# A change to a kernel

A Trainium2 kernel in raw Bass. Each change is traced through the code before it is run; then its result is given, and at the end why.

## The inputs

From the reference program:

~~~python
kernel_name = 'mk_pixart_seq_d2_seqx_r4_b3f794'
~~~

The reference program's inputs, by name, type and shape:

~~~text
x: float32 [2, 1024, 256]
cond_1024: float32 [2, 256]
ctx_1024: float32 [2, 154, 256]
L0_xcond_ln_gamma: float32 [256]
L0_xcond_ln_beta: float32 [256]
L0_xcond_Wq: float32 [256, 256]
L0_xcond_Wk: float32 [256, 256]
L0_xcond_Wv: float32 [256, 256]
L0_xcond_router_W: float32 [768, 3]
L0_xcond_router_b: float32 [3]
L0_xcond_e_w1: float32 [3, 768, 512]
L0_xcond_e_b1: float32 [3, 512]
L0_xcond_e_w2: float32 [3, 512, 256]
L0_xcond_e_b2: float32 [3, 256]
L0_xcond_gate_w1: float32 [768, 256]
L0_xcond_gate_b1: float32 [256]
L0_xcond_gate_w2: float32 [256, 256]
L0_xcond_gate_b2: float32 [256]
L0_xcond_out_w: float32 [256, 256]
L0_xcond_out_b: float32 [256]
L1_xcond_Wq: float32 [256, 256]
L1_xcond_bq: float32 [256]
L1_xcond_Wkv: float32 [256, 512]
L1_xcond_bkv: float32 [512]
L1_xcond_Wp: float32 [256, 256]
L1_xcond_bp: float32 [256]
L1_xcond_Wss_q: float32 [256, 512]
L1_xcond_bss_q: float32 [512]
L1_xcond_Wss_kv: float32 [256, 512]
L1_xcond_bss_kv: float32 [512]
~~~

## The kernel

This version passes the check below. Parts that the changes do not touch are left out, as marked.

~~~python
from contextlib import ExitStack
import concourse.bass as bass
from concourse import mybir
F32 = mybir.dt.float32
F32R = mybir.dt.float32r
ALU = mybir.AluOpType
ACT = mybir.ActivationFunctionType
AX = mybir.AxisListType
P = 128
BATCH, SEQ, D, CTX = 2, 1024, 256, 154
KC = D // P
TILE = 256
NSUB = TILE // P
TPB = SEQ // TILE
NT = BATCH * TPB
TAIL = CTX - P
EXPERTS, RH = 3, 512
ZCOLS = D + EXPERTS * RH
UCOLS = 256
NU = ZCOLS // UCOLS
HEADS, DH = 16, D // 16
PAIRS = HEADS // 2
GROUPS = HEADS // 4
PACKS = GROUPS // 2
STACK = 96
# ... lines 26 to 32 left out
SLOTS = 6
URING = 3
MRING = 3
MODS = 4
LAST = NT - 1
# ... lines 38 to 42 left out
C_VEC = 151
# ... lines 44 to 46 left out
C_RW = C_VEC + 26
C_RB = C_RW + 18
# ... lines 49 to 69 left out
def packed(np, v):
    rows = lambda w: w.reshape(-1, P, w.shape[-1]).transpose(1, 0, 2)
    columns = lambda w: w.reshape(-1, P).T
# ... lines 73 to 78 left out
    hidden = np.concatenate([v["L0_xcond_gate_w1"]] + [v["L0_xcond_e_w1"][e] for e in range(EXPERTS)], axis=1)
# ... lines 80 to 93 left out
    proj = v["L1_xcond_Wp"].reshape(HEADS, DH, D)[heads].reshape(PACKS, 2, 4, DH, D).transpose(2, 1, 3, 0, 4)
# ... lines 95 to 98 left out
    bias = np.concatenate([v["L0_xcond_gate_b1"], v["L0_xcond_e_b1"].reshape(-1)])
# ... lines 100 to 106 left out
STEPS = {
    "tensor": {
# ... lines 109 to 117 left out
        "keyx": ["t"],
        "key": ["k", "v", "vt"],
        "bias2": ["m"],
# ... lines 121 to 127 stand in the diff
        "query": ["q"],
        "most": ["s"],
# ... lines 130 to 164 left out
    "vector": {
# ... lines 166 to 177 left out
        "key": ["k", "kh", "kl", "v", "vt"],
        "ln": ["var"],
# ... lines 180 to 185 stand in the diff
        "evac": ["o"],
        "res": ["u", "x"],
        "qn": ["var", "shift"],
# ... lines 189 to 199 left out
    "gpsimd": {
# ... lines 201 to 203 left out
        "split": ["l"],
        "keyn": ["rstd", "xh"],
# ... lines 206 to 211 stand in the diff
        "sel": ["s"],
        "zero": ["h", "l0", "l1"],
        "bias": ["x"],
# ... lines 215 to 241 left out
LOOP = 2 * NU
AGAIN = TPB - 1
# ... lines 244 to 250 stand in the diff
    "score": (32, 32.1, 32.1, 32.7, 33.5, 33.7, 34.2, 34.3, 34.3, 35.4, 35.5, 35.6),
    "value": (33.88, 34.18, 35.92, 35.93), "raw": (35.5, 36.9), "sum": 36.4, "sums": (38.1, 47.7),
    "out": (38.34, 56.69), "outl": (43.37, 97.85), "bias": 26.2, "proj": 43.6, "last": (16, 59.3), "reload": 45.3, "init": 5.2,
}
PLAN_OF = {
    0: {
        "most": (21.92, 23.13, 24.17, 24.59, 25.33, 27.11, 27.44, 28.14), "qlow": 19.3, "query": 19.9, "qn": 17.5,
# ... lines 258 to 264 stand in the diff
    },
    3: {
# ... lines 267 to 271 left out
    6: {
        "init": 6.5, "score": (30.5, 30.6, 30.6, 31.3, 31.4, 31.6, 31.9, 31.9, 31.9, 32.5, 32.6, 33),
        "raw": (34.4, 34.5), "proj": 47.7, "most": (21.9, 22, 24.8, 25.8, 26.5, 27.3, 27.4, 28),
        "value": (31.83, 31.84, 34.15, 34.75), "norm": 1.79, "stack": (16.3, 16.7, 21.5, 21.9),
    },
    7: {
# ... lines 278 to 296 stand in the diff
def schedule():
    table = []
    def place(slot, *keys):
        for key in keys:
            table.append((slot, key))
# ... lines 302 to 306 left out
    for name in ("ln", "silu", "group", "gsplit", "setup2", "bias1", "cb", "bq"):
        place(SETUP[name], (name, 0))
    for u in range(NU):
# ... lines 310 to 316 stand in the diff
    place(SETUP["ck"], ("ck", 1))
    for i in range(MODS):
        place(SETUP["mod"][i], ("mod", i))
# ... lines 320 to 328 left out
    for t in range(NT):
        at = FIRST + LOOP * t
        for u in range(NU):
# ... lines 332 to 336 left out
            elif u % 2 == 0:
                place(begin + plan(t, "p"), ("evac", t, u // 2))
            if t == AGAIN:
# ... lines 340 to 346 stand in the diff
        if t >= PLAIN:
            place(at + plan(t, "init"), ("init", t))
        for r in range(GROUPS):
# ... lines 350 to 364 left out
        place(at + plan(t, "proj"), ("proj" if t < LAST else "lead", t))
        if t == LAST:
            for i in range(2):
# ... lines 368 to 373 stand in the diff
    def delay(key):
        return delays.get(f"{key[0]}_last" if key[1] == LAST else key[0], delays.get(key[0], 0.0))
    placed = [(slot + delay(key), key) for slot, key in schedule()]
    placed.sort(key=lambda item: item[0])
# ... lines 378 to 391 left out
def build(nc, a, out):
    with ExitStack() as ctx:
# ... lines 394 to 398 left out
        O = psum("token_bank", [P, 512])
        H = psum("head_bank", [P, 512])
        S = psum("score_banks", [P, MRING, 512])
# ... lines 402 to 404 left out
        at = [(nc.sbuf_base + 63) // 64 * 64]
        def put(name, shape, dt=F32, offset=None):
            size = 4
            for n in shape[1:]:
                size *= n
            o = at[0] if offset is None else offset
            if offset is None:
                at[0] += (size + 31) // 32 * 32
            return nc.alloc_sbuf_tensor_at(name, shape, dt, offset=o)
        def run(start, parts):
            made = []
            for name, shape, dt in parts:
                made.append(put(name, shape, dt, offset=start))
                size = 4
                for n in shape[1:]:
                    size *= n
                start += (size + 31) // 32 * 32
            return made + [start]
        CN = put("constants", [P, NCONST])
        ident = CN[:, C_ID:C_ID + P]
        GAM, BET, BQ0, BK = (CN[:, C_VEC + i:C_VEC + i + KC] for i in (V_GAMMA, V_BETA, V_BQ, V_BK))
        CO = CN[:, C_VEC + V_COND:C_VEC + V_COND + BATCH * KC].rearrange("p (b k) -> p k b", k=KC)
        B2T = CN[:, C_VEC + V_B2:C_VEC + V_B2 + EXPERTS * KC].rearrange("p (e k) -> p k e", k=KC)
        BSS = CN[:, C_VEC + V_BSS:C_VEC + V_BSS + 8]
        RW = CN[:, C_RW:C_RW + 18].rearrange("p (k e) -> p k e", e=EXPERTS)
        RB = CN[:, C_RB:C_RB + EXPERTS]
# ... lines 431 to 442 left out
        WQl = put("query_w_low", [P, KC, D], F32R)
# ... lines 444 to 450 stand in the diff
        VA = [put(f"head_values{b}", [P, HEADS, 2 * DH]) for b in range(BATCH)]
        VT = [put(f"head_values_tail{b}", [P, HEADS, 2 * DH]) for b in range(BATCH)]
# ... lines 453 to 458 left out
        BQ = put("query_bias", [P, KC, BATCH])
# ... lines 460 to 467 left out
        TC = put("condition_tanh", [P, KC, BATCH])
        ST2 = put("stats2", [P, 2, 6])
# ... lines 470 to 476 stand in the diff
        MX = put("head_maxima", [P, NSUB, HEADS])
        WSS = put("modulation_w_raw", [P, 2, KC, 2 * D], offset=at[0] + 2 * 4 * NSUB * D)
        X = put("tokens", [P, SLOTS, NSUB, D])
# ... lines 480 to 490 stand in the diff
        FW0, FW1, OW, used1 = run(keys1_at, [
            ("context_and_value_w", [P, KC * 160 + KC * D], F32), ("context_and_key_w", [P, KC * 160 + KC * D], F32),
            ("out_w_raw", [P, KC, D], F32)])
# ... lines 494 to 500 stand in the diff
        G = put("gate", [P, NSUB, D])
        high_at = at[0]
# ... lines 503 to 506 left out
        PTh = put("probs_T_high", [P, 2, TILE], F32R)
        PTl = put("probs_T_low", [P, 2, TILE], F32R)
        PTD = put("probs_T_tail", [P, 2, TILE], F32R)
        EB = put("exps", [P, NSUB, CTX], offset=at[0])
        xhat_at = at[0]
# ... lines 512 to 526 stand in the diff
                               (name + "outs_low", [P, PACKS, TILE], F32R), (name + "outs_packed", [P, PACKS, TILE], F32)])
        SD, AH, AL, PK, _ = out_buffers(exps_at, "")
        SDL, AHL, ALL, PKL, _ = out_buffers(weights_at, "last_")
# ... lines 530 to 538 left out
        NMS, SELT, SELB, after = run(weights_at + 2 * 4 * KC * ZCOLS + 4 * ZCOLS, [
            ("max_halves", [MROWS, 2, TILE], F32R), ("head_rows_of_tails", [MROWS, PAIRS // 2, P], F32R), ("head_rows", [MROWS, PAIRS], F32R)])
# ... lines 541 to 544 left out
        XH2, KX, K1, after = run(R1, [("x_hat2", [P, 2, D], F32), ("ctx_mod_T", [P, KC, 224], F32),
                                      ("keys1", [P, KC, KCOLS], F32)])
        keep = R1 + 3 * 4 * KC * TILE
        assert after <= keep
        KMH, KML, VTM, after = run(keep, [("keys1_high", [P, KC, 2, CTX], F32R), ("keys1_low", [P, KC, 2, CTX], F32R),
                                          ("tail_values", [P, D], F32)])
# ... lines 551 to 562 stand in the diff
        PP = put("pair_rows", [KROWS, 2, CTX], F32R)
        BX = put("expert_bias", [P, 2, D], offset=bias_at)
        BX3 = put("expert_bias3", [P, D], offset=columns_at)
        steps_of = {}
        def step_sem(engine, stage):
            made = sem(f"{engine}_{stage}")
# ... lines 569 to 575 stand in the diff
        (scalar_cv, scalar_ck, scalar_fold, scalar_gsplit, scalar_unit, scalar_vw, scalar_vt, scalar_w2,
         scalar_silu, scalar_split, scalar_keyx, scalar_bias2, scalar_norm, scalar_low, scalar_att,
         scalar_route, scalar_logit, scalar_z, scalar_h, scalar_gate, scalar_xhat, scalar_qx, scalar_query,
         scalar_row, scalar_score, scalar_raw, scalar_out) = (
# ... lines 580 to 591 stand in the diff
        fold_loaded = [sem(f"fold{u}_loaded") for u in range(1, NU)]
        gate_w_loaded = sem("gate_w_loaded")
# ... lines 594 to 617 left out
        def upto(semaphore, key, step):
            names = steps_of[id(semaphore)]
            return instance(key) * len(names) + names.index(step) + 1
        ring_of = ring_users()
        class Count:
            n = 0
            def one(self):
                self.n += 1
                return 1
# ... lines 627 to 678 left out
        def _(sp):
# ... lines 680 to 758 left out
            def row(key):
# ... lines 760 to 763 left out
                high, low, rows = row_source(t, h)
# ... lines 765 to 769 left out
            def unstack(key):
                sp.wait_ge(gpsimd_zero, upto(gpsimd_zero, key, "l1"))
                for r in range(GROUPS):
                    rows = slice(32 * r, 32 * r + 32)
# ... lines 774 to 778 left out
            def proj(key):
# ... lines 780 to 793 left out
                    sp.wait_ge(tensor_key, upto(tensor_key, ("key", 1), "vt"))
# ... lines 795 to 804 left out
        def _(act):
            def setup(key):
                act.dma_start(BR[:, :], a["hidden_bias"]).then_inc(hidden_bias_loaded, 16)
            def silu(key):
                act.wait_ge(small_loaded, 16)
                nc.scalar.activation(TC[:, :, :], CO[:, :, :], ACT.Tanh, scale=0.5).then_inc(scalar_silu, 1)
            def context_v(key):
                b = key[1]
# ... lines 813 to 819 stand in the diff
                act.wait_ge(tensor_ck, upto(tensor_ck, key, "k"))
                if b:
                    act.wait_ge(tensor_fold, upto(tensor_fold, ("fold", 0), "A"))
                nc.scalar.copy(KTT[:, :, 0:CTX], S[:, 1, 0:320].rearrange("p (k n) -> p k n", k=KC)[:, :, 0:CTX]).then_inc(scalar_ck, 1)
            def fold(key):
                b = key[1]
                act.wait_ge(tensor_fold, upto(tensor_fold, key, "A"))
# ... lines 827 to 854 left out
            def split(key):
# ... lines 856 to 858 left out
            def expert_bias(key):
# ... lines 860 to 867 left out
            def keyx(key):
# ... lines 869 to 878 left out
            def norm(key):
# ... lines 880 to 905 left out
            def logit(key):
                t = key[1]
                act.wait_ge(vector_logit, upto(vector_logit, key, "s"))
                for s in range(NSUB):
                    last = nc.scalar.activation(PR[:, t % 2, s, :], LG[:, s, :], ACT.Exp, bias=RT[:, 0, s:s + 1],
                                                accum_out=RT[:, 1, s:s + 1])
                last.then_inc(scalar_logit, 1)
# ... lines 913 to 955 left out
            def query(key):
# ... lines 957 to 964 left out
                for f in range(KC):
                    nc.scalar.activation(QH[:, f, :], H[:, TILE * f:TILE * f + TILE], ACT.Identity,
                                         bias=BQ[:, f, b:b + 1]).then_inc(scalar_query, 1)
            def row(key):
                t, h = key[1:]
                act.wait_ge(tensor_row, upto(tensor_row, key, "m"))
                high, _, rows = row_source(t, h)
# ... lines 972 to 979 left out
                    act.wait_ge(tensor_value, upto(tensor_value, ("value", t, (w - ERING) // 3), "v"))
                elif t == LAST:
                    act.wait_ge(tensor_value, upto(tensor_value, ("value", NEXT, GROUPS - 1), "v"))
                elif t:
                    act.wait_ge(tensor_proj, upto(tensor_proj, ("proj", t - 1), "o"))
# ... lines 985 to 988 left out
                act.wait_ge(tensor_value, upto(tensor_value, ("value", t, 2 * h + 1), "v"))
# ... lines 990 to 1008 left out
        def _(dve):
            v = nc.vector
            results = Count()
            def statistics(own_sem, key, chunks, stats, mean_var, source):
                for s, rows in chunks:
                    v.bn_stats(stats[0:rows, s, :], source(s)[0:rows, :]).then_inc(vector_results, results.one())
                dve.wait_ge(vector_results, results.n)
                for s, rows in chunks:
                    v.bn_aggr(mean_var[0:rows, s, :], stats[0:rows, s, :]).then_inc(vector_results, results.one())
                dve.wait_ge(vector_results, results.n)
                v.tensor_scalar(mean_var[:, :, 1], mean_var[:, :, 1], EPS, None, ALU.add).then_inc(own_sem, 1)
            tokens = [(s, P) for s in range(NSUB)]
            def split_low(dst, full, high):
                return v.tensor_tensor(dst, full, raw(high), ALU.subtract)
            def setup(key):
# ... lines 1024 to 1031 stand in the diff
                dve.wait_ge(vector_results, results.n)
                split_low(BRL[:, :], BR[:, :], BRH[:, :]).then_inc(vector_bias1, 1)
            def silu(key):
                dve.wait_ge(scalar_silu, upto(scalar_silu, key, "tc"))
                v.scalar_tensor_tensor(out=COT[:, :, :], in0=TC[:, :, :], scalar=1.0, in1=CO[:, :, :],
                                       op0=ALU.add, op1=ALU.mult).then_inc(vector_silu, 1)
            def groups(key):
                dve.wait_ge(small_loaded, 16)
                dve.wait_ge(vector_setup, upto(vector_setup, ("setup", 0), "fill"))
# ... lines 1041 to 1049 left out
            def mod(key):
# ... lines 1051 to 1054 left out
                v.scalar_tensor_tensor(out=MOD[:, m, :], in0=S[:, i % 2, 0:2 * BATCH].rearrange("p (m b) -> p m b", m=2),
                                       scalar=0.5, in1=BSS[:, m].unsqueeze(2).to_broadcast([P, 2, BATCH]),
                                       op0=ALU.mult, op1=ALU.add).then_inc(vector_mod, 1)
            def query_bias(key):
# ... lines 1059 to 1061 left out
                dve.wait_ge(tensor_bq, upto(tensor_bq, key, "bq"))
                v.tensor_tensor(BQ[:, :, :], S[:, 1, 0:KC * BATCH].rearrange("p (f b) -> p f b", f=KC),
                                BQ0[:, :].unsqueeze(2).to_broadcast([P, KC, BATCH]), ALU.add).then_inc(vector_bq, 1)
            def fold(key):
                b = key[1]
# ... lines 1067 to 1082 stand in the diff
                split_low(VWl[:, unit_columns(u)], w_bank(b, u), VWh[:, unit_columns(u)]).then_inc(vector_vw, 1)
            def context_tail(key):
                u = key[1]
                rows = slice(STACK, STACK + 2)
# ... lines 1087 to 1099 left out
                dve.wait_ge(tensor_cb, upto(tensor_cb, key, "cb"))
# ... lines 1101 to 1117 left out
            def pair_keys(key):
# ... lines 1119 to 1162 left out
            def ln(key):
# ... lines 1164 to 1168 left out
            def att(key):
# ... lines 1170 to 1174 left out
                bank = halves(H[:, :])
                v.tensor_reduce(SM0[:, 0, :], bank[:, :, 0:CTX], AX.X, ALU.max, negate=True)
                v.tensor_tensor(LG[:, :, :], bank[:, :, CTX:CTX + EXPERTS],
                                RC[:, b, :].unsqueeze(1).to_broadcast([P, NSUB, EXPERTS]), ALU.add).then_inc(vector_att, 1)
            def prob(key):
                t = key[1]
                dve.wait_ge(scalar_att, upto(scalar_att, ("att", t), "e1"))
                v.reciprocal(SM0[:, 2, :], SM0[:, 1, :]).then_inc(vector_prob, 1)
            def route(key):
                t = key[1]
# ... lines 1185 to 1198 stand in the diff
                v.reciprocal(RT[:, 2, :], RT[:, 1, :]).then_inc(vector_results, results.one())
                dve.wait_ge(vector_results, results.n)
                for s in range(NSUB):
                    last = v.tensor_scalar(PR[:, t % 2, s, :], PR[:, t % 2, s, :], RT[:, 2, s:s + 1], None, ALU.mult)
                last.then_inc(vector_logit, 1)
            def hidden(key):
                t, u = key[1:]
                dve.wait_ge(scalar_z, upto(scalar_z, key, "t"))
                v.scalar_tensor_tensor(out=TB[:, ring(t, u), :], in0=TB[:, ring(t, u), :], scalar=1.0,
                                       in1=Z[:, hidden_bank(t, u), :], op0=ALU.add, op1=ALU.mult).then_inc(vector_z, 1)
            def init(key):
# ... lines 1210 to 1213 left out
                for e in range(EXPERTS):
                    if e:
                        dve.wait_ge(vector_results, results.n)
                    for s in range(NSUB):
                        p, bias = PR[:, t % 2, s, e:e + 1], BX[:, e, :] if e < 2 else BX3[:, :]
# ... lines 1219 to 1226 left out
            def evac(key):
# ... lines 1228 to 1235 left out
                for s in range(NSUB):
                    bank, p = O[:, D * s:D * s + D], PR[:, t % 2, s, j - 1:j]
# ... lines 1238 to 1243 left out
            def res(key):
# ... lines 1245 to 1251 left out
            def qn(key):
# ... lines 1253 to 1281 left out
            def row(key):
                t, h = key[1:]
                high, low, rows = row_source(t, h)
# ... lines 1285 to 1287 left out
            def sums(key):
# ... lines 1289 to 1314 left out
            def outs(key):
                t, h = key[1:]
                g = packs_of(t, h)
                spread, _, _, packed = out_tiles(t)
# ... lines 1319 to 1325 left out
            def outs_low(key):
                t, h = key[1:]
                g = packs_of(t, h)
                _, high, low_, packed = out_tiles(t)
                dve.wait_ge(scalar_out, upto(scalar_out, key, "h"))
                split_low(low_[:, g, :], packed[:, g, :], high[:, g, :]).then_inc(vector_outl, 1)
            def last_add(key):
                i = key[1]
                dve.wait_ge(tensor_last, upto(tensor_last, key, "o"))
                dve.wait_ge(gpsimd_bias, upto(gpsimd_bias, ("bias", LAST), "x"))
                v.tensor_tensor(X[:, LAST % SLOTS, i, :], X[:, LAST % SLOTS, i, :], proj_bank(LAST, i),
                                ALU.add).then_inc(vector_last, 1)
            def proj(key):
                t = key[1]
                dve.wait_ge(tensor_proj, upto(tensor_proj, key, "o"))
                dve.wait_ge(gpsimd_bias, upto(gpsimd_bias, key, "x"))
# ... lines 1342 to 1348 stand in the diff
                if key[0] in parts:
                    parts[key[0]](key)
        @block.gpsimd
        def _(pool):
# ... lines 1353 to 1355 left out
            def setup_values(key):
# ... lines 1357 to 1364 left out
                for b in range(BATCH):
                    for g in range(GROUPS):
                        columns = slice(sum_row(g), sum_row(g) + 4)
# ... lines 1368 to 1384 left out
                    pool.wait_ge(tensor_keyx, upto(tensor_keyx, ("keyx", b - 1), "t"))
# ... lines 1386 to 1393 left out
            def ln(key):
                rstd(key, vector_ln, gpsimd_ln, RS0[:, :], MV0[:, :, 1])
            def qn(key):
                rstd(key, vector_qn, gpsimd_qn, RS1[:, :], MV1[:, :, 1])
            def zeros(key):
                p = nc.gpsimd
# ... lines 1400 to 1407 stand in the diff
            def select(key):
# ... lines 1409 to 1417 left out
            def low(key):
# ... lines 1419 to 1421 left out
            def hidden(key):
# ... lines 1423 to 1427 left out
                nc.gpsimd.tensor_tensor(SL[:, ring(t, u), :], TB[:, ring(t, u), :], raw(SH[:, ring(t, u), :]),
                                        ALU.subtract).then_inc(gpsimd_h, 1)
            def norm(key):
                t = key[1]
# ... lines 1432 to 1437 stand in the diff
                    last = nc.gpsimd.tensor_scalar(XH0[:, s, :], X[:, t % SLOTS, s, :], MV0[:, s, 0:1], RS0[:, s:s + 1],
                                                   ALU.subtract, ALU.mult)
                last.then_inc(gpsimd_norm, 1)
            def prob(key):
                t = key[1]
                pool.wait_ge(vector_prob, upto(vector_prob, key, "r"))
                if t:
                    pool.wait_ge(tensor_prob, upto(tensor_prob, ("prob", t - 1), "p"))
# ... lines 1446 to 1452 left out
            def split(key):
# ... lines 1454 to 1456 left out
            def projection_bias(key):
# ... lines 1458 to 1462 left out
                nc.gpsimd.tensor_tensor(x, x, BP[:, :].unsqueeze(1).to_broadcast([P, NSUB, D]), ALU.add).then_inc(gpsimd_bias, 1)
            def sums(key):
# ... lines 1465 to 1467 left out
                    pool.wait_ge(vector_out, upto(vector_out, ("out", t - 1, 0), "o"))
                if t == NEXT:
# ... lines 1470 to 1477 stand in the diff
        @block.tensor
        def _(pe):
            mm = nc.tensor.matmul
# ... lines 1481 to 1485 left out
            def plain(out_, pairs):
                for i, (l, r) in enumerate(pairs):
                    last = mm(out_, l, r, start=(i == 0), stop=(i == len(pairs) - 1))
                return last
# ... lines 1490 to 1509 left out
            def fold(key):
# ... lines 1511 to 1516 left out
                for m in range(KC):
                    last = plain(S[:, 2, 160 * m:160 * m + CTX],
                                 [(SCW[2][:, k, P * m:P * m + P], KTT[:, k, 0:CTX]) for k in range(KC)])
# ... lines 1520 to 1530 stand in the diff
                    pe.wait_ge(again_loaded[u % 2], 16 * (u // 2 + 1))
                    ring_free(key)
                    slices = WS[:, u % 2, :, :]
                else:
# ... lines 1535 to 1537 left out
                    elif u == 1:
                        pe.wait_ge(vector_fold, upto(vector_fold, ("fold", 0), "RC"))
# ... lines 1540 to 1599 left out
            def keyx(key):
# ... lines 1601 to 1610 left out
            def pair_keys(key):
# ... lines 1612 to 1625 left out
            def expert_bias(key):
                i = key[1]
                if i:
                    pe.wait_ge(scalar_bias2, upto(scalar_bias2, ("bias2", 0), "b"))
                else:
                    pe.wait_ge(vector_w2, upto(vector_w2, ("w2", NU - 1), "l"))
                for j in range(2 - i):
                    e = 1 + 2 * i + j
                    last = mm(V0[:, D * j:D * j + D], BSEL[:, e:e + 1].to_broadcast([P, P]), CB[:, :], start=True, stop=True)
                last.then_inc(tensor_bias2, 1)
            def norm(key):
# ... lines 1637 to 1643 stand in the diff
                last.then_inc(tensor_norm, 1)
            def att(key):
                t = key[1]
                b = t // TPB
                pe.wait_ge(scalar_norm, upto(scalar_norm, ("norm", t), "n1"))
                if t >= 2:
                    pe.wait_ge(vector_query, upto(vector_query, ("query", t - 2), "q1"))
                if t % TPB == 0:
                    pe.wait_ge(vector_fold, upto(vector_fold, ("fold", b), "RC"))
                    pe.wait_ge(scalar_fold, upto(scalar_fold, ("fold", b), "A"))
# ... lines 1654 to 1657 left out
            def prob(key):
                t = key[1]
                pe.wait_ge(gpsimd_prob, upto(gpsimd_prob, key, "p"))
                for s in range(NSUB):
# ... lines 1662 to 1678 stand in the diff
                for m in range(KC):
                    exact(half, (WNh[:, m, c], WNl[:, m, c]), (NXh[:, t % 2, m, :], NXl[:, t % 2, m, :]), m == 0, False)
# ... lines 1681 to 1703 left out
            def hidden(key):
                t, u = key[1:]
                hidden_half(t, u, 1).then_inc(tensor_z, 1)
            def second(key):
# ... lines 1708 to 1724 left out
                for i in range(2):
                    wh, wl = (GWh[:, i, :], GWl[:, i, :]) if u == 0 else (W2h[:, 2 * (u - 1) + i, :], W2l[:, 2 * (u - 1) + i, :])
                    for s in range(NSUB):
                        c = slice(TILE * i + P * s, TILE * i + P * s + P)
                        bank = O[:, D * s:D * s + D]
# ... lines 1730 to 1734 left out
            def qx(key):
                t = key[1]
                pe.wait_ge(scalar_xhat, upto(scalar_xhat, ("xhat", t), "xh"))
# ... lines 1738 to 1744 stand in the diff
                    for s in range(NSUB):
                        last = pe.transpose(H[:, TILE * m + P * s:TILE * m + P * s + P], XH1[:, s, P * m:P * m + P], ident)
                last.then_inc(tensor_qx, 1)
            def query(key):
                t = key[1]
                pe.wait_ge(vector_qlow, upto(vector_qlow, ("qlow", t), "x1"))
                if t == 0:
                    pe.wait_ge(gpsimd_split, upto(gpsimd_split, ("split", 0), "l"))
# ... lines 1753 to 1771 left out
            def most(key):
# ... lines 1773 to 1785 left out
                bank = S[:, ring_of[key][0], 0:2 * CTX]
                if t == LAST:
                    r, f = divmod(c, 2)
                    columns = slice(P * s, P * s + P)
# ... lines 1790 to 1793 left out
            def row(key):
                t, h = key[1:]
                rows = row_source(t, h)[2]
# ... lines 1797 to 1801 left out
            def score(key):
# ... lines 1803 to 1813 left out
                for j in range(2):
# ... lines 1815 to 1817 left out
                    bank = S[:, ring_of[key][0], TILE * j:TILE * j + TILE]
# ... lines 1819 to 1826 left out
            def value(key):
# ... lines 1828 to 1847 left out
            def proj_part(t, s, packs):
                _, high, low_, _ = out_tiles(t)
# ... lines 1850 to 1853 left out
            def proj(key):
# ... lines 1855 to 1874 left out
            def fill(key):
                if key[1] == 0:
                    pe.wait_ge(vector_evac, upto(vector_evac, ("evac", LAST, EXPERTS), "o"))
# ... lines 1878 to 1884 stand in the diff
                if key[0] in parts:
# ... lines 1886 to 1892 left out
    for name, value in packed(np, inputs).items():
# ... lines 1894 to 1899 left out
~~~

## The check

Each version is built for the chip and then run in the instruction-level simulator with its race detector on. The run must end, and the outputs must be finite and agree with the reference within bounds. A version can fail by a data race, a semaphore race, a deadlock, NaN or inf, wrong values, a read of memory that it has not written, or a refusal by the build. The simulator fills memory that was never written with NaN and refuses most reads of bytes that still belong to an earlier tile. The race detector takes semaphore waits and drains, with what follows from them, as order. Queue order serves between TensorE's matmuls and transposes, except in the row-tile case below; on another engine it does not order a compute instruction's write after an earlier compute instruction's read, whatever the distance. It also counts as data races, when nothing orders them, two engines on one PSUM bank and 32-partition quadrant, reads included; two matmuls from different row tiles of one tiling mode into one bank and quadrant; and two Pool instructions in which different Q7 cores both read or both write the same 16 partitions, the cores being counted from each operand's start partition. A wait on an engine's compute instruction covers its earlier compute instructions. Most reads of SBUF or PSUM bytes last written under another tensor's name are refused, padding included.

## Change 1, to the kernel above

~~~diff
--- before.py
+++ after.py
@@ -121,7 +121,7 @@
         "norm": ["t"],
         "att": ["s"],
         "prob": ["p"],
-        "logit": ["l"],
+        "rows": ["r"],
         "z": ["z"],
         "p": ["p"],
         "qx": ["t"],
@@ -180,6 +180,7 @@
         "att": ["t"],
         "prob": ["r"],
         "route": ["pl", "dl"],
+        "rows": ["c"],
         "logit": ["l", "s", "prob"],
         "z": ["s"],
         "init": ["b"],
@@ -206,6 +207,8 @@
         "ln": ["rstd"],
         "norm": ["xh"],
         "prob": ["p"],
+        "rmul": ["m"],
+        "rsum": ["s"],
         "low": ["n"],
         "h": ["l"],
         "qn": ["rstd"],
@@ -244,7 +247,7 @@
 FIRST = 5
 PLAN = {
     "dup": (37.2, 49.2), "za": -0.4, "step": 1.99, "z": 0.38, "h": 1.5, "p": 3.3, "again": -6.4, "vw": -38.8,
-    "ln": -5.7, "norm": 1.6, "low": 6.6, "att": 7.9, "prob": 9.1, "route": 12.3, "logit": 14.4, "res": 17.4,
+    "ln": -5.7, "norm": 1.6, "low": 6.6, "att": 7.9, "prob": 9.1, "route": 12.3, "rmul": 10, "rsum": 11, "rows": 13.4, "logit": 14.4, "res": 17.4,
     "qn": 18.4, "shift": 18.5, "xhat": 19.3, "qx": 19.54, "qlow": 20.1, "query": 20.7,
     "most": (22.11, 22.29, 23.89, 24.92, 26.01, 26.34, 27.35, 28.05), "row": (29.2, 30.6),
     "stack": (15.3, 16.8, 20.9, 23.1),
@@ -258,7 +261,7 @@
         "h": 1.3, "qx": 18.7, "xhat": 18.2,
     },
     1: {
-        "logit": 15.4, "z": 0.62, "ln": 0.2,
+        "z": 0.62, "ln": 0.2,
     },
     2: {
         "ln": 0.2,
@@ -278,19 +281,19 @@
         "route": 13.2, "most": (19.2, 19.2, 19.3, 19.4, 19.4, 19.6, 20.3, 20.5), "init": 5.6, "sums": (28.4, 36), "bias": 21,
         "za": -0.73, "score": (22.06, 22.59, 22.73, 23.07, 23.16, 23.16, 23.63, 23.73, 24.03, 24.23, 24.34, 24.54),
         "outl": (33.4, 33.8), "row": (19.96, 21.53), "h": 1.2, "p": 3.5, "last": (39.5, 39.7), "query": 18.06,
-        "xhat": 17.7, "value": (23.2, 23.5, 24.7, 25.8), "proj": 38, "logit": 14.9, "out": (27.3, 33.2),
+        "xhat": 17.7, "value": (23.2, 23.5, 24.7, 25.8), "proj": 38, "logit": 13.2, "out": (27.3, 33.2),
         "raw": (23.1, 28.7), "qlow": 18, "qx": 17.62, "dup": (24.9, 28.7), "step": 1.96,
     },
 }
 SETUP = {
     "vw": (1.6, 3, 3.8, 4.5, 6.1, 7.7, 8.2), "vt": (0.8, 2, 2.9, 3.9, 7.1, 9.1, 10.7),
     "unit": (0.99, 2.23, 3.75, 4.08, 9.23, 9.4, 9.94), "w2": (7.4, 10.3, 11.1, 13, 14.2, 17.9), "norm": -0.3,
-    "low": 1.7, "att": 2, "prob": 2.8, "route": 3.8, "logit": 4.75, "cb": 4.3, "bq": 12.2, "split": (8.74, 13.12),
+    "low": 1.7, "att": 2, "prob": 2.8, "rmul": 2.9, "rsum": 3, "route": 3.8, "logit": 4.75, "cb": 4.3, "bq": 12.2, "split": (8.74, 13.12),
     "keyn": (11.4, 12.5), "keyx": (12.4, 13.8), "key": (13.4, 17.8), "mod": (9.2, 9.6, 10.3, 10.6), "ck": 10.8,
     "fold": (0.6, 12), "late": (6.6, 14.9), "ln": -6.8, "silu": -0, "group": 1.1, "gsplit": 5.6, "setup2": -12,
     "bias1": -7.9,
     "fill": (120.23, 120.27, 120.77, 120.82, 121.09, 121.76, 121.98, 127.05, 127.63, 128.86, 129.54, 129.71, 131.45, 131.47),
-    "sel": 114.7, "unstack": 105, "bias2": (26.4, 26.7), "zero": 102.7,
+    "sel": 114.7, "unstack": 105, "bias2": (26.4, 26.7), "zero": 103.2,
 }
 def parts_of(t):
     return 2 if t == LAST else 1
@@ -310,7 +313,7 @@
         place(SETUP["unit"][u], ("unit", u))
         place(SETUP["vw"][u], ("vw", 0, u))
         place(SETUP["vt"][u], ("vt", u))
-    for name in ("norm", "low", "att", "prob", "route", "logit"):
+    for name in ("norm", "low", "att", "prob", "rmul", "rsum", "route", "logit"):
         place(SETUP[name], (name, 0))
     for u in range(1, NU):
         place(SETUP["w2"][u - 1], ("w2", u))
@@ -340,7 +343,7 @@
                 place(begin + plan(t, "again"), ("again", u))
                 place(begin + plan(t, "vw"), ("vw", 1, u))
         if t:
-            for name in ("ln", "norm", "low", "att", "prob", "route", "logit"):
+            for name in ("ln", "norm", "low", "att", "prob", "rmul", "rsum", "route", "logit"):
                 place(at - LOOP + plan(t, name), (name, t))
         for name in ("res", "qn", "shift", "xhat", "qx", "qlow", "query"):
             place(at + plan(t, name), (name, t))
@@ -368,6 +371,7 @@
                 place(at + plan(t, "last")[i], ("last", i))
         elif t + SLOTS < NT:
             place(at + plan(t, "reload"), ("reload", t))
+    place(FIRST + LOOP * AGAIN + PLAN["rows"], ("rows", 0))
     return table
 def order(engine):
     delays = DELAY[engine]
@@ -444,7 +448,6 @@
         WPh = put("proj_w_high", [P, PACKS, D], F32R)
         WPl = put("proj_w_low", [P, PACKS, D], F32R)
         A = put("score_w", [P, BATCH, KC, CTX + EXPERTS])
-        VRC = put("router_context", [P, BATCH, 2, 8], F32R)
         RC = put("router_const", [P, BATCH, EXPERTS])
         keys_at = at[0]
         KS = [put(f"pair_keys{b}", [KROWS, PAIRS, 2, CTX], F32R) for b in range(BATCH)]
@@ -470,7 +473,7 @@
         MV2 = put("mean_var2", [P, 2, 2])
         RS2 = put("rstd2", [P, 2])
         SM0 = put("softmax_small", [P, 3, NSUB])
-        VRF = put("router_context_full", [P, 2, 4])
+        at[0] += 32
         LG = put("router_logits", [P, NSUB, EXPERTS])
         PR = put("router_probs", [P, 2, NSUB, EXPERTS])
         RT = put("router_small", [P, 3, NSUB])
@@ -480,11 +483,10 @@
         slices_at = at[0]
         WKV = put("kv_w_raw", [P, KC, 2 * D], offset=at[0])
         WS = put("w_slice", [P, 2, KC, UCOLS])
-        VTT1 = put("values_T1", [P, KC, P])
-        LT = [put(f"tail_rows{b}", [P, KC, 32]) for b in range(BATCH)]
-        SCW2, KTT, VTT0, OB, used0 = run(keys_at, [
+        VL1 = put("values_T1", [P, KC, P + 32])
+        SCW2, KTT, VL0, OB, used0 = run(keys_at, [
             ("query_score_w_raw", [P, KC, D], F32), ("keys_T", [P, KC, 160], F32),
-            ("values_T0", [P, KC, P], F32),
+            ("values_T0", [P, KC, P + 32], F32),
             ("out_b_row", [P, D], F32)])
         keys1_at = keys_at + 4 * PAIRS * 2 * CTX
         assert used0 <= keys1_at
@@ -494,7 +496,10 @@
         assert used1 <= keys1_at + 4 * PAIRS * 2 * CTX
         CXT = [part[:, 0:KC * 160].rearrange("p (k n) -> p k n", k=KC) for part in (FW0, FW1)]
         SCW = [part[:, KC * 160:].rearrange("p (k n) -> p k n", k=KC) for part in (FW0, FW1)] + [SCW2]
-        VTT = (VTT0, VTT1)
+        VL = (VL0, VL1)
+        VTT = [part[:, :, 0:P] for part in VL]
+        LT = [part[:, :, P:P + 32] for part in VL]
+        at[0] += 256
         hidden_at = at[0]
         TB = put("hidden", [P, 2, 512])
         ACC = put("expert_sum", [P, NSUB, D])
@@ -512,15 +517,16 @@
         XH0 = put("x_hat0", [P, NSUB, D])
         NXf = put("normed", [P, KC, TILE])
         PB = put("probs", [P, NSUB, P + STACK])
+        TERMS = put("router_terms", [P, NSUB, EXPERTS, CTX], offset=xhat_at)
         GWR, CBF, CBH, _ = run(hidden_at, [("gate_out_raw", [P, KC, D], F32), ("second_bias_full", [P, D], F32),
                                            ("second_bias_high", [P, D], F32R)])
         BR, BRH, BRL, _ = run(high_at, [("hidden_bias", [ZCOLS // BCOLS, BCOLS], F32), ("hidden_bias_high", [ZCOLS // BCOLS, BCOLS], F32R),
                                         ("hidden_bias_low", [ZCOLS // BCOLS, BCOLS], F32R)])
         R1 = at[0]
-        QH, XQh, XQl, QS, E, RAW, SUM, end1 = run(R1, [
+        QH, XQh, XQl, QS, E, RAW, end1 = run(R1, [
             ("queries_high", [P, KC, TILE], F32R), ("query_in_high", [P, KC, TILE], F32R), ("query_in_low", [P, KC, TILE], F32R),
             ("query_stack", [KROWS, PAIRS, TILE], F32R), ("exp_ring", [P, ERING, 512], F32),
-            ("outs_and_sums", [P, GROUPS, TILE], F32), ("sums", [P, TILE], F32)])
+            ("outs_and_sums", [P, GROUPS, TILE], F32)])
         exps_at = R1 + 3 * 4 * KC * TILE + 4 * PAIRS * TILE
         def out_buffers(start, name):
             return run(start, [(name + "sums_spread", [P, PACKS, TILE], F32), (name + "outs_high", [P, PACKS, TILE], F32R),
@@ -551,12 +557,14 @@
         assert after <= exps_at
         WPR = put("proj_w_raw", [P, PACKS, D], offset=exps_at)
         at[0] = max(end1, end2)
+        VR = put("router_rows", [P, EXPERTS, CTX])
+        RTS = put("router_sums", [P, NSUB, EXPERTS])
         setup_at = at[0]
         CXL = put("context_tokens", [P, BATCH, 2, D])
         QL = put("queries_low", [P, KC, TILE], F32R, offset=at[0])
         WQR = put("query_w_raw", [P, KC, D])
         XH1 = put("x_hat1", [P, NSUB, D], offset=R1 + 2 * 4 * KC * TILE)
-        BP, NMH, NML, _ = run(setup_at, [("proj_bias", [P, D], F32), ("max_high", [HEADS, TILE], F32R),
+        SUM, BP, NMH, NML, _ = run(setup_at, [("sums", [P, TILE], F32), ("proj_bias", [P, D], F32), ("max_high", [HEADS, TILE], F32R),
                                          ("max_low", [HEADS, TILE], F32R)])
         bias_at = at[0]
         BV = put("value_bias_row", [P, D])
@@ -569,7 +577,7 @@
             steps_of[id(made)] = STEPS[engine][stage]
             return made
         (tensor_cv, tensor_ck, tensor_fold, tensor_vw, tensor_vt, tensor_w2, tensor_cb, tensor_mod, tensor_bq,
-         tensor_keyx, tensor_key, tensor_bias2, tensor_norm, tensor_att, tensor_prob, tensor_logit, tensor_z,
+         tensor_keyx, tensor_key, tensor_bias2, tensor_norm, tensor_att, tensor_prob, tensor_rows, tensor_z,
          tensor_p, tensor_qx, tensor_query, tensor_most, tensor_row, tensor_score, tensor_value, tensor_proj,
          tensor_last) = (
             step_sem("tensor", s) for s in STEPS["tensor"])
@@ -580,12 +588,12 @@
             step_sem("scalar", s) for s in STEPS["scalar"])
         (vector_setup, vector_bias1, vector_fold, vector_vw, vector_vt, vector_w2, vector_cb, vector_silu,
          vector_group, vector_mod, vector_bq, vector_keyn, vector_key, vector_ln, vector_att, vector_prob,
-         vector_route, vector_logit, vector_z, vector_init, vector_evac, vector_res, vector_qn, vector_qlow,
+         vector_route, vector_rows, vector_logit, vector_z, vector_init, vector_evac, vector_res, vector_qn, vector_qlow,
          vector_query, vector_most, vector_row, vector_dup, vector_sums, vector_out, vector_outl, vector_proj,
          vector_last) = (
             step_sem("vector", s) for s in STEPS["vector"])
         (gpsimd_setup2, gpsimd_gsplit, gpsimd_unit, gpsimd_split, gpsimd_keyn, gpsimd_ln, gpsimd_norm,
-         gpsimd_prob, gpsimd_low, gpsimd_h, gpsimd_qn, gpsimd_sel, gpsimd_zero, gpsimd_bias, gpsimd_sum) = (
+         gpsimd_prob, gpsimd_rmul, gpsimd_rsum, gpsimd_low, gpsimd_h, gpsimd_qn, gpsimd_sel, gpsimd_zero, gpsimd_bias, gpsimd_sum) = (
             step_sem("gpsimd", s) for s in STEPS["gpsimd"])
         vector_results = sem("vector_results")
         small_loaded = sem("small_loaded")
@@ -813,7 +821,7 @@
                 act.wait_ge(tensor_cv, upto(tensor_cv, key, "v"))
                 act.wait_ge(vector_setup, upto(vector_setup, ("setup", 0), "fill"))
                 columns = context_bank(b)[:, 0:320].rearrange("p (k n) -> p k n", k=KC)
-                nc.scalar.copy(VTT[b][:, :, :], columns[:, :, 0:P]).then_inc(scalar_cv, 1)
+                nc.scalar.copy(VTT[b], columns[:, :, 0:P]).then_inc(scalar_cv, 1)
                 nc.scalar.copy(LT[b][:, :, 0:TAIL], columns[:, :, P:CTX]).then_inc(scalar_cv, 1)
             def context_k(key):
                 b = key[1]
@@ -1024,8 +1032,8 @@
                 v.memset(PB[:, :, :], 0.0).then_inc(vector_setup, 1)
                 v.memset(HALF[:, :], -0.5)
                 for b in range(BATCH):
-                    v.memset(LT[b][:, :, :], 0.0)
-                v.memset(VRF[:, :, :], 0.0).then_inc(vector_setup, 1)
+                    last = v.memset(LT[b], 0.0)
+                last.then_inc(vector_setup, 1)
             def hidden_bias(key):
                 dve.wait_ge(hidden_bias_loaded, 16)
                 v.tensor_copy(BRH[:, :], BR[:, :]).then_inc(vector_results, results.one())
@@ -1067,16 +1075,12 @@
                 if b == 0:
                     dve.wait_ge(small_loaded, 16)
                     dve.wait_ge(vector_setup, upto(vector_setup, ("setup", 0), "fill"))
-                v.tensor_copy(A[:, b, :, CTX:CTX + EXPERTS], RW[:, 0:KC, :])
+                last = v.tensor_copy(A[:, b, :, CTX:CTX + EXPERTS], RW[:, 0:KC, :])
                 dve.wait_ge(tensor_fold, upto(tensor_fold, key, "VR"))
-                v.tensor_copy(VRF[:, 0, 0:EXPERTS], S[:, 0, 0:EXPERTS])
-                v.tensor_copy(VRF[0:STACK, 1, 0:EXPERTS], S[0:STACK, 0, 4:4 + EXPERTS]).then_inc(vector_results, results.one())
-                dve.wait_ge(vector_results, results.n)
-                v.tensor_copy(VRC[:, b, :, 0:4], VRF[:, :, :]).then_inc(vector_results, results.one())
-                dve.wait_ge(vector_results, results.n)
-                split_low(VRC[:, b, 0, 4:8], VRF[:, 0, :], VRC[:, b, 0, 0:4])
-                split_low(VRC[64:STACK, b, 1, 0:4], VRF[64:STACK, 1, :], VRC[64:STACK, b, 1, 0:4]).then_inc(vector_fold, 1)
-                v.tensor_tensor(RC[:, b, :], S[:, 0, 8:8 + EXPERTS], RB[:, :], ALU.add).then_inc(vector_fold, 1)
+                if b == 0:
+                    last = v.tensor_copy(VR[:, :, :], S[:, 0, 0:EXPERTS * CTX].rearrange("p (e n) -> p e n", e=EXPERTS))
+                last.then_inc(vector_fold, 1)
+                v.tensor_tensor(RC[:, b, :], S[:, 0, 480:480 + EXPERTS], RB[:, :], ALU.add).then_inc(vector_fold, 1)
             def context_w(key):
                 b, u = key[1:]
                 dve.wait_ge(scalar_vw, upto(scalar_vw, key, "h"))
@@ -1185,14 +1189,17 @@
                 dve.wait_ge(scalar_route, upto(scalar_route, key, "pd"))
                 split_low(PTl[:, t % 2, :], H[:, 0:TILE], PTh[:, t % 2, :]).then_inc(vector_route, 1)
                 split_low(PTD[32:64, t % 2, :], H[32:64, TILE:2 * TILE], PTD[32:64, t % 2, :]).then_inc(vector_route, 1)
+            def rows_copy(key):
+                dve.wait_ge(tensor_rows, upto(tensor_rows, ("rows", 0), "r"))
+                dve.wait_ge(gpsimd_rmul, upto(gpsimd_rmul, ("rmul", TPB - 1), "m"))
+                v.tensor_copy(VR[:, :, :], H[:, 0:EXPERTS * CTX].rearrange("p (e n) -> p e n", e=EXPERTS)).then_inc(vector_rows, 1)
             def logit(key):
                 t = key[1]
-                dve.wait_ge(tensor_logit, upto(tensor_logit, key, "l"))
                 dve.wait_ge(vector_att, upto(vector_att, ("att", t), "t"))
-                parts_of = H[:, 0:8 * NSUB].rearrange("p (s i e) -> p i s e", i=2, e=4)
-                v.tensor_tensor(LG[:, :, :], LG[:, :, :], parts_of[:, 1, :, 0:EXPERTS], ALU.add).then_inc(vector_results, results.one())
+                dve.wait_ge(gpsimd_rsum, upto(gpsimd_rsum, ("rsum", t), "s"))
+                v.tensor_reduce(RTS[:, :, :], TERMS[:, :, :, 0:CTX // 2], AX.X, ALU.add).then_inc(vector_results, results.one())
                 dve.wait_ge(vector_results, results.n)
-                v.tensor_tensor(LG[:, :, :], LG[:, :, :], parts_of[:, 0, :, 0:EXPERTS], ALU.add).then_inc(vector_logit, 1)
+                v.tensor_tensor(LG[:, :, :], LG[:, :, :], RTS[:, :, :], ALU.add).then_inc(vector_logit, 1)
                 dve.wait_ge(vector_logit, upto(vector_logit, key, "l"))
                 v.tensor_reduce(RT[:, 0, :], LG[:, :, :], AX.X, ALU.max, negate=True).then_inc(vector_logit, 1)
                 dve.wait_ge(scalar_logit, upto(scalar_logit, key, "ex"))
@@ -1342,7 +1349,7 @@
                 v.tensor_tensor(X[:, t % SLOTS, :, :], X[:, t % SLOTS, :, :], halves((H if t == NEXT else V0)[:, :]), ALU.add).then_inc(vector_proj, 1)
             parts = {"setup": setup, "bias1": hidden_bias, "silu": silu, "group": groups, "fold": fold,
                      "vw": context_w, "vt": context_tail, "w2": w2, "cb": bias_out, "mod": mod, "bq": query_bias, "keyn": keyn, "key": pair_keys, "ln": ln,
-                     "att": att, "prob": prob, "route": route, "logit": logit, "z": hidden, "init": init, "evac": evac,
+                     "att": att, "prob": prob, "route": route, "rows": rows_copy, "logit": logit, "z": hidden, "init": init, "evac": evac,
                      "res": res, "qn": qn, "shift": shift, "qlow": qlow, "query": query, "most": most, "row": row, "dup": dup, "outl": outs_low, "sums": sums,
                      "out": outs, "proj": proj, "last": last_add}
             for key in order("vector"):
@@ -1400,8 +1407,10 @@
                 pool.wait_ge(tensor_score, upto(tensor_score, ("score", TPB - 1, SCORES - 1), "s"))
                 p.memset(raw(LKH[:, :, :, :]), 0.0).then_inc(gpsimd_zero, 1)
                 pool.wait_ge(tensor_vw, upto(tensor_vw, ("vw", 1, NU - 1), "m"))
+                pool.wait_ge(tensor_rows, upto(tensor_rows, ("rows", 0), "r"))
                 p.memset(raw(LKL[0][:, :, :]), 0.0).then_inc(gpsimd_zero, 1)
                 pool.wait_ge(tensor_prob, upto(tensor_prob, ("prob", LAST), "p"))
+                pool.wait_ge(vector_logit, upto(vector_logit, ("logit", LAST), "l"))
                 pool.wait_ge(tensor_att, upto(tensor_att, ("att", LAST), "s"))
                 pool.wait_ge(gpsimd_low, upto(gpsimd_low, ("low", LAST), "n"))
                 p.memset(raw(LKL[1][:, :, :]), 0.0).then_inc(gpsimd_zero, 1)
@@ -1432,6 +1441,7 @@
                 pool.wait_ge(gpsimd_ln, upto(gpsimd_ln, ("ln", t), "rstd"))
                 if t:
                     pool.wait_ge(gpsimd_prob, upto(gpsimd_prob, ("prob", t - 1), "p"))
+                    pool.wait_ge(vector_logit, upto(vector_logit, ("logit", t - 1), "l"))
                 else:
                     pool.wait_ge(x_loaded[0], 16)
                 for s in range(NSUB):
@@ -1470,8 +1480,26 @@
                     pool.wait_ge(tensor_z, upto(tensor_z, ("z", LAST, NU - 1), "z"))
                 both = out_tiles(t)[0]
                 nc.gpsimd.tensor_tensor(both[:, :, :], RAW[:, 0:2, :], RAW[:, 2:4, :], ALU.add).then_inc(gpsimd_sum, 1)
+            def router_mul(key):
+                t = key[1]
+                pool.wait_ge(gpsimd_prob, upto(gpsimd_prob, ("prob", t), "p"))
+                pool.wait_ge(gpsimd_low, upto(gpsimd_low, ("low", t), "n"))
+                pool.wait_ge(scalar_norm, upto(scalar_norm, ("norm", t), "n1"))
+                if t == 0:
+                    pool.wait_ge(vector_fold, upto(vector_fold, ("fold", 0), "VR"))
+                elif t == TPB:
+                    pool.wait_ge(vector_rows, 1)
+                for e in range(EXPERTS):
+                    last = nc.gpsimd.tensor_tensor(TERMS[:, :, e, :], PB[:, :, 0:CTX], VR[:, e, :].unsqueeze(1).to_broadcast([P, NSUB, CTX]),
+                                                   ALU.mult)
+                last.then_inc(gpsimd_rmul, 1)
+            def router_sum(key):
+                t = key[1]
+                pool.wait_ge(gpsimd_rmul, upto(gpsimd_rmul, ("rmul", t), "m"))
+                half = CTX // 2
+                nc.gpsimd.tensor_tensor(TERMS[:, :, :, 0:half], TERMS[:, :, :, 0:half], TERMS[:, :, :, half:CTX], ALU.add).then_inc(gpsimd_rsum, 1)
             parts = {"setup2": setup_values, "gsplit": gate_split, "unit": unit, "split": split, "keyn": keyn, "ln": ln, "norm": norm, "prob": prob,
-                     "low": low, "h": hidden, "qn": qn, "zero": zeros, "sel": select, "bias": projection_bias, "sum": sums}
+                     "low": low, "h": hidden, "qn": qn, "zero": zeros, "sel": select, "bias": projection_bias, "sum": sums, "rmul": router_mul, "rsum": router_sum}
             for key in order("gpsimd"):
                 if key[0] in parts:
                     parts[key[0]](key)
@@ -1520,11 +1548,18 @@
                 last.then_inc(tensor_fold, 1)
                 pe.wait_ge(small_loaded, 16)
                 pe.wait_ge(scalar_cv, upto(scalar_cv, ("cv", b), "lt"))
-                plain(S[:, 0, 0:EXPERTS], [(VTT[b][:, k, :], RW[:, KC + k, :]) for k in range(KC)])
-                for j in range(3):
-                    plain(S[32 * j:32 * j + 32, 0, 4:4 + EXPERTS], [(LT[b][:, k, :], RW[:, KC + k, :]) for k in range(KC)])
-                plain(S[:, 0, 8:8 + EXPERTS], [(CO[:, k, b:b + 1].to_broadcast([P, P]), RW[:, 2 * KC + k, :])
-                                               for k in range(KC)]).then_inc(tensor_fold, 1)
+                if b == 0:
+                    router_rows(S[:, 0, :], b)
+                plain(S[:, 0, 480:480 + EXPERTS], [(CO[:, k, b:b + 1].to_broadcast([P, P]), RW[:, 2 * KC + k, :])
+                                                   for k in range(KC)]).then_inc(tensor_fold, 1)
+            def router_rows(bank, b):
+                for e in range(EXPERTS):
+                    last = plain(bank[:, CTX * e:CTX * e + CTX],
+                                 [(RW[:, KC + k, e:e + 1].to_broadcast([P, P]), VL[b][:, k, 0:CTX]) for k in range(KC)])
+                return last
+            def rows_again(key):
+                pe.wait_ge(vector_route, upto(vector_route, ("route", TPB), "dl"))
+                router_rows(H[:, :], 1).then_inc(tensor_rows, 1)
             def context_w(key):
                 b, u = key[1:]
                 if b:
@@ -1637,7 +1672,9 @@
                 t = key[1]
                 pe.wait_ge(gpsimd_norm, upto(gpsimd_norm, key, "xh"))
                 if t:
-                    pe.wait_ge(vector_logit, upto(vector_logit, ("logit", t - 1), "l"))
+                    pe.wait_ge(vector_route, upto(vector_route, ("route", t - 1), "dl"))
+                    if t == TPB + 1:
+                        pe.wait_ge(vector_logit, upto(vector_logit, ("logit", TPB), "l"))
                 for m in range(KC):
                     for s in range(NSUB):
                         last = pe.transpose(H[:, TILE * m + P * s:TILE * m + P * s + P], XH0[:, s, P * m:P * m + P], ident)
@@ -1662,17 +1699,6 @@
                     pe.transpose(H[:, P * s:P * s + P], PB[:, s, 0:P], ident)
                     last = pe.transpose(H[0:STACK, TILE + P * s:TILE + P * s + P], PB[:, s, P:P + STACK], ident)
                 last.then_inc(tensor_prob, 1)
-            def logit(key):
-                t = key[1]
-                b = t // TPB
-                pe.wait_ge(vector_route, upto(vector_route, ("route", t), "dl"))
-                for s in range(NSUB):
-                    c = slice(P * s, P * s + P)
-                    mm(H[:, 8 * s:8 * s + 8], PTh[:, t % 2, c], VRC[:, b, 0, :], start=(s == 0), stop=False, skip_group_check=True)
-                    mm(H[:, 8 * s:8 * s + 4], PTl[:, t % 2, c], VRC[:, b, 0, 0:4], start=False, stop=False, skip_group_check=True)
-                    last = mm(H[:, 8 * s:8 * s + 4], PTD[0:STACK, t % 2, c], VRC[0:STACK, b, 1, 0:4], start=False, stop=True,
-                              skip_group_check=True)
-                last.then_inc(tensor_logit, 1)
             def hidden_half(t, u, i):
                 c = slice(UCOLS * u + P * i, UCOLS * u + P * i + P)
                 half = Z[:, hidden_bank(t, u), TILE * i:TILE * i + TILE]
@@ -1738,7 +1764,7 @@
                 if t + 2 < NT:
                     pe.wait_ge(scalar_norm, upto(scalar_norm, ("norm", t + 2), "n1"))
                 elif t + 1 < NT:
-                    pe.wait_ge(vector_logit, upto(vector_logit, ("logit", t + 1), "l"))
+                    pe.wait_ge(vector_route, upto(vector_route, ("route", t + 1), "dl"))
                 else:
                     pe.wait_ge(vector_query, upto(vector_query, ("query", t - 1), "q1"))
                 for m in range(KC):
@@ -1878,7 +1904,7 @@
                 for _ in range(4):
                     mm(O[:, 0:TILE], WPh[:, 0, 0:P], WPh[:, 0, :], start=True, stop=True)
             parts = {"warm": warm_up, "fill": fill, "cv": context_v, "ck": context_k, "fold": fold, "vw": context_w, "vt": context_tail, "w2": w2, "cb": bias_out, "mod": mod, "bq": query_bias,
-                     "keyx": keyx, "key": pair_keys, "bias2": expert_bias, "norm": norm, "att": att, "prob": prob, "logit": logit,
+                     "keyx": keyx, "key": pair_keys, "bias2": expert_bias, "norm": norm, "att": att, "prob": prob, "rows": rows_again,
                      "za": hidden_first, "z": hidden, "p": second, "qx": qx, "query": query, "most": most, "row": row,
                      "score": score, "value": value, "proj": proj, "lead": lead, "last": last_proj}
             for key in order("tensor"):
~~~

### Trace

1. The hunks in order.
- STEPS: tensor `logit` becomes `rows`. Vector gains `rows`; Pool gains `rmul` and `rsum`.
- Plans: slots for the new keys. The tile 1 `logit` override goes, the tile 7 one becomes 13.2, and `zero` becomes 103.2.
- `schedule`: places `rmul` and `rsum` per tile, and `rows` once in tile AGAIN.
- SBUF: `VRC`, `VRF` and both `LT` go. `VL0/VL1` hold `VTT` and `LT`. `TERMS` sits at `xhat_at`, `VR` and `RTS` are new, and `SUM` moves to `setup_at`.
- Semaphores: renamed and added in the unpack lists.
- ACT and DVE setup: use the `VTT` and `LT` views.
- DVE: `fold` copies `VR`, `rows_copy` is new, `logit` reduces `TERMS`.
- Pool: new waits in `zeros` and `norm`; new `router_mul` and `router_sum`.
- PE: `fold` makes router rows, `rows_again` writes H, `logit` goes, and the waits in `norm` and `qx` change.

2. Is the arithmetic the same? The old logits added `probs @ (V·RW)` to `LG`. Now `router_rows` broadcasts one `RW` column as the stationary operand, so every partition holds the row V·RW[e] of 154 values. `VL[b][:, k, 0:CTX]` reads 128 `VTT` columns and then `LT` columns 0..25, which ACT writes as `LT[b][:, :, 0:TAIL]`. The three rows occupy columns 0..461 of S bank 0 and the constant uses 480..482, inside 512. Each `plain` closes its group before the next opens. By the Trainium skill's PSUM page, a first matmul clears bits and not data, so earlier rows survive. Values agree.

3. Folding: `half` = 77. `router_sum` adds columns 77..153 into 0..76, and DVE reduces 0..76 over X into `RTS` [P,2,3]. All 154 terms count once. Pool operands are SBUF only.

4. Does `TERMS` trample live data? It takes 2·3·154·4 = 3696 bytes from `xhat_at`; `XH0` and `NXf` take 4096 there, so `PB` is clear. `EB` also lies at that offset. `router_mul(t)` waits on Pool `prob` (the `EB` reader), on `low` and on scalar `norm`. Pool `prob` waits on `vector_prob`, which follows ACT `att`, DVE `att` and the PE score of tile t, so the PE readers are done too.

5. The other direction: `norm(t+1)` on Pool writes `XH0` after `vector_logit` step `l` of t. That add waits for the reduce, which waits for `rsum`, which waits for `rmul`. Later `NXf` and `EB` writes follow that `norm` through PE. `PB` is rewritten by `prob(t+1)`, ordered through the same chain. The `LKL[1]` memset gains `vector_logit` of LAST. At slot 103.2 it follows `logit(7)` at 5+84+13.2 = 102.2.

6. Who writes `VR` before each read? Batch 0: DVE `fold` under `vector_fold` VR, awaited at t = 0. Batch 1: `rows_copy`, after `rmul(3)` has finished, awaited at t = 4 by `vector_rows` ≥ 1. In `fold` with b = 1, `last` is the copy into `A`, so both increments still come.

7. `VL1` must live until `rows_again`. The layout keeps its total: 1024+256+256 becomes 1280, and `at[0] += 256` restores 1536. The memset of `LKL[0]` gains a wait on `tensor_rows`. `VL0` ends 256 bytes later, with 2048+1280+1280+1024 = 5632 under 9856. `LT0` now lies under `KS[0]`. Its last PE reader `vt` is at 10.7 and PE `key` at 13.4, and a wait on that covers earlier PE work.

8. Bank H: `rows_again` waits on `route(4)` step `dl`, after which the transposed probabilities have been read. `norm(5)` waits on `logit(4)`, which follows `rows_copy`, whose own wait on `tensor_rows` covers the write. With `logit` off PE, the other tiles need only `route`. The reader of H in `att` is ahead of that.

9. `SUM` at `setup_at`: 1024 for it, 1024 for `BP`, 1024 each for the maxima, 4096 in all, exactly `CXL`. The tile users come after setup. The lines that load `BP` are left out. `VR` adds 1856 and `RTS` 32, less the 1024 that left the run; growth is small.

10. Can Pool wait at `rmul(4)` for ever? With at = 5+14·3, `rmul(4)` is at +10, PE and DVE `rows` at +13.4, `route(4)` at +12.3. Pool is held from +10 until `rows_copy` completes. PE must reach `rows` without needing a later Pool step. By base plan, `h(3,4)` is at 7.96+1.5 = 9.46, before `rmul`, and `h(3,5)` at 11.45, after it. `p(3,4)` at 11.26 needs the first and is free. `p(3,5)` is at 9.95+3.3 = 13.25, which would precede `rows` by 0.15 and need `h(3,5)`. That would be a cycle. Do the base numbers apply? An override table `3: {` exists for this very tile, with its contents left out. Per-engine delays are added in `order`, and the lines that place `h` and `p` are left out too. So the printed lines show a narrow hazard without settling it.

11. Other Pool work held behind `rmul(4)`: `bias(2)` at 26.2−14 = 12.2, wanted only by a projection at 43.6. `sum(1)` at 36.4−28 = 8.4 comes earlier. `qn(2)` is at 4.4. None of these closes a cycle. `z(3,6)` at 12.32 reuses the ring slot of `h(3,4)`, done before +10.

12. Weighing: data order, values, bytes and names hold on every printed path. The riskiest new access is `TERMS` over `XH0`, `NXf` and `EB`, closed by the `vector_logit` wait added to Pool `norm`. What remains is the Pool hold in step 10, a deadlock only if the unseen tile 3 plan and delays leave `p(3,5)` before `rows`. The forecast is a pass, with deadlock as the serious alternative.

Verdict before the run: it passes the check (chance of passing: 60 in 100).

### Result

The version deadlocked.

~~~text
DeadlockException: Deadlock detected!
simulate(): machine quiescent with 43 timeline(s) still parked — deadlock:
  core 0 I-1057: parked on SemWait { wait: SyncWait { sync_type: semaphore, id: 116, ant_name: Some("tensor_z"), wait_mode: sem_ge_imm, wait_value: Some(28), wait_reg: None }, receive_overhead_ns: 4 }
  core 0 I-2314: parked on SemWait { wait: SyncWait { sync_type: semaphore, id: 117, ant_name: Some("tensor_p"), wait_mode: sem_ge_imm, wait_value: Some(26), wait_reg: None }, receive_overhead_ns: 11 }
  core 0 I-3266: parked on SemWait { wait: SyncWait { sync_type: semaphore, id: 170, ant_name: Some("vector_rows"), wait_mode: sem_ge_imm, wait_value: Some(1), wait_reg: None }, receive_overhead_ns: 35 }
  core 0 I-367: parked on SemWait { wait: SyncWait { sync_type: semaphore, id: 180, ant_name: Some("vector_row"), wait_mode: sem_ge_imm, wait_value: Some(3), wait_reg: None }, receive_overhead_ns: 0 }
  core 0 I-5172: parked on SemWait { wait: SyncWait { sync_type: semaphore, id: 198, ant_name: Some("gpsimd_h"), wait_mode: sem_ge_imm, wait_value: Some(26), wait_reg: None }, receive_overhead_ns: 29 }
[cut]
~~~

## Trying a fix

Step 10 found this cycle, but one unit late: `gpsimd_h` 26 is h(3,4), which PE's p(3,4) needs before `rows`. Pool stands at `vector_rows` 1 in `rmul(4)`, so it likely precedes h(3,4) in Pool's order. Only `rmul(4)` and `rsum(4)` need moving.

~~~diff
--- before.py
+++ after.py
@@ -345,5 +345,6 @@
         if t:
             for name in ("ln", "norm", "low", "att", "prob", "rmul", "rsum", "route", "logit"):
-                place(at - LOOP + plan(t, name), (name, t))
+                held = {"rmul": 4.1, "rsum": 3.3}.get(name, 0.0) if t == TPB else 0.0
+                place(at - LOOP + plan(t, name) + held, (name, t))
         for name in ("res", "qn", "shift", "xhat", "qx", "qlow", "query"):
             place(at + plan(t, name), (name, t))
~~~

The base slots become 61.1 and 61.3, after h(3,5) at 58.45 and h(3,6) at 60.44, yet before h(4,0) at 62.5 and norm(5) at 62.6, whose wait needs `rsum(4)`. PE can then reach `rows` at 60.4. Waits and bytes stay as they were. The left-out delays and the tile 3 plan could still cross that window, and a fault in later tiles may have been hidden. Chance of passing: 69 in 100.

The patched version passed the check.

The pass confirms the cycle and that the move cures it; the patched version was not run on a chip. `held` adds no wait. It gives up the early slots of `rmul(4)` and `rsum(4)`, now at base 61.1 and 61.3 against `logit(4)` at 61.4. "Only `rmul(4)` and `rsum(4)` need moving" is proven as enough, not as the sole repair. The window rests on base slots; the delays and the tile 3 plan are left out, so that the real order closes no cycle is shown by the run and not by the printed lines.

## Why change 1 failed

The rule comes from `order` and the queues: each engine takes its keys in slot order, so a wait stops everything behind it. A step may wait only for work that needs nothing behind that wait. Before the change no printed Pool step waited for a router product; PE's `logit` made it and DVE read it. A chip would hang too (not run): the waits are in the program, and the Trainium skill's hang page names unsatisfiable semaphore waits as a cause.

The trace in hindsight. Step 10 found the right kind of cycle and then let it go. From base numbers it set `p(3,5)` at 13.25, before `rows` at 13.4, and `h(3,5)` at 11.45, after `rmul(4)` at 10. That is already a deadlock on the printed base numbers, yet it was called "a narrow hazard" and step 12 forecast a pass. The shape alone was the warning: a Pool step at 57 waits for a PE and DVE pair at 60.4, while `step` is 1.99 and each `h` feeds a `p`.

Two details did not hold in the real order. Step 10 put `h(3,4)` "before `rmul`" and called `p(3,4)` "free"; the run met the cycle at that very pair. Step 11 repeats this when it says that `h(3,4)` is "done before +10"; its finding on `bias(2)`, `sum(1)` and `qn(2)` is not contradicted. Step 12 is false where it allows a deadlock "only if" `p(3,5)` stays before `rows`: `p(3,4)` before `rows`, with `h(3,4)` behind `rmul(4)`, was enough.

To carry over. When a change makes an in-order engine wait for a step with a later slot on other queues, list every item between the two slots, or so close to either that an unprinted delay or plan could carry it across, that crosses those queues; if printed numbers put one producer behind the wait and its consumer ahead of the releasing step, forecast deadlock.
